# A change to a kernel

A Trainium2 kernel in raw Bass. Each change is traced through the code before it is run; then its result is given, and at the end why.

## The inputs

The reference program's inputs, by name, type and shape:

~~~text
x: float32 [6250, 128]
src: int32 [106250]
dst: int32 [106250]
edge_attr_64: float32 [106250, 64]
edge_weight: float32 [106250]
L0_gnn_W1: float32 [128, 192]
L0_gnn_b1: float32 [128]
L0_gnn_W2: float32 [128, 128]
L0_gnn_b2: float32 [128]
L0_gnn_Wih: float32 [384, 128]
L0_gnn_bih: float32 [384]
L0_gnn_Whh: float32 [384, 128]
L0_gnn_bhh: float32 [384]
L1_gnn_W: float32 [128, 128]
L1_gnn_bias: float32 [128]
L2_gnn_W: float32 [128, 128]
L2_gnn_b: float32 [128]
L2_gnn_prelu_w: float32 [1]
L3_gnn_W1: float32 [128, 256]
L3_gnn_b1: float32 [256]
L3_gnn_W2: float32 [256, 256]
L3_gnn_b2: float32 [256]
L3_gnn_W3: float32 [256, 128]
L3_gnn_b3: float32 [128]
~~~

## The kernel

This version passes the check below. Parts that the changes do not touch are left out, as marked.

~~~python
from contextlib import ExitStack
import concourse.bass as bass
from concourse import mybir
P = 128
N = 6250
E = 106250
FD = 128
ED = 64
HID = 256
NB = (N + P - 1) // P
NP = NB * P
TS = 16
PT = TS // 2
STEPS = -(-E // (P * TS))
T = STEPS * TS
# ... lines 16 to 22 left out
CB = 7
CHUNKS = NB // CB
# ... lines 25 to 28 left out
I32 = mybir.dt.int32
# ... lines 30 to 32 left out
AX = mybir.AxisListType
def free_at_first(eng, *sems):
    for sem in sems:
        eng.sem_inc(sem, 1)
class Chain:
    def __init__(self, eng, sem):
        self.eng, self.sem, self.n = eng, sem, 0
    def step(self, ins):
        self.n += 1
        ins.then_inc(self.sem, 1)
        self.eng.wait_ge(self.sem, self.n)
def wait_apart(eng, sem, value, passed):
    eng.wait_ge(sem, value)
    eng.sem_inc(passed, 1)
def per_row(col, n):
    return col.unsqueeze(2).to_broadcast([col.shape[0], col.shape[1], n])
def per_block(row, k):
    return row.unsqueeze(1).to_broadcast([row.shape[0], k, row.shape[1]])
def build(nc, a, out):
    with ExitStack() as ctx:
        def sb(name, shape, dt=F32, c=ctx):
            return c.enter_context(nc.sbuf_tensor(name, shape, dt))
        phase_sems = []
        def sem(name):
            phase_sems.append(nc.alloc_semaphore(name=name))
            return phase_sems[-1]
# ... lines 59 to 67 left out
        iota_row = sb("iota_row", [P, P])
        ident = sb("ident", [P, P])
        ones = sb("ones", [P, P])
# ... lines 71 to 90 left out
        w1xT = sb("w1xT", [P, FD])
# ... lines 92 to 100 left out
        prelu = biases[:, 3 * FD + 2 * HID:3 * FD + 2 * HID + 1]
# ... lines 102 to 104 left out
        with ExitStack() as c:
# ... lines 106 to 117 left out
            ps_rep = c.enter_context(nc.psum_tensor("ps_rep", [P, 2, 1024], F32))
# ... lines 119 to 122 left out
            with nc.Block() as block:
                @block.sync
                def _(sp):
                    sp.dma_start(rows_i[:], a["dst_rows"]).then_inc(rows_in, 16)
                    sp.dma_start(src_i[:], a["src_cols"]).then_inc(edges_in, 16)
                    sp.dma_start(dst_i[:], a["dst_cols"]).then_inc(edges_in, 16)
                    sp.dma_start(weight[:], a["w_cols"]).then_inc(edges_in, 16)
# ... lines 130 to 132 left out
                    for to, name in loads:
                        sp.dma_start(to[:], a[name]).then_inc(weights_in, 16)
                    sp.wait_ge(edges_in, 48)
                    sp.wait_ge(weights_in, 16 * len(loads))
# ... lines 137 to 141 left out
                def _(dve):
                    chain = Chain(dve, a_dve)
                    nc.vector.memset(ones[:], 1.0).then_inc(ones_done, 1)
# ... lines 145 to 152 left out
                    for q, v in enumerate((lo, hi)):
                        nc.vector.tensor_tensor(diag[:, q], per_block(ident[:], TR // P), per_row(v[:], P),
                                                ALU.mult).then_inc(diags_done, 1)
# ... lines 156 to 159 left out
                    chain.step(nc.vector.tensor_tensor(local0[:], span[:], rep[:, 0, 0:T], ALU.subtract))
                    chain.step(nc.vector.tensor_copy(first0[:], rep[0:1, 0, :]))
                    chain.step(nc.vector.tensor_tensor(span[:], rep[:, 1, 0:T], rep[:, 0, 0:T], ALU.subtract))
                    chain.step(nc.vector.tensor_reduce(span_m[:], span[:], AX.X, ALU.max))
# ... lines 164 to 167 left out
                    chain.step(nc.vector.tensor_scalar(span_m[:], span_m[:], 1.0, None, ALU.add))
# ... lines 169 to 174 left out
                def _(pe):
                    pe.wait_ge(ones_done, 1)
                    pe.wait_ge(diags_done, 2)
                    for q in range(2):
                        for b in range(TR // P):
                            mm = nc.tensor.matmul(ps_rep[:, q, b * P:(b + 1) * P], ones[:], diag[:, q, b, :],
                                                  start=True, stop=True)
                    mm.then_inc(rep_done, 1)
                    pe.wait_ge(weights_in, 16 * 12)
                    nc.tensor.matmul(ps_w[:, 0, 0:3 * FD], w2[:], wihT[:], start=True, stop=True)
                    nc.tensor.matmul(ps_w[:, 1, 0:3 * FD], b2r[:], wihT[:], start=True, stop=True).then_inc(wmul_done, 1)
        with ExitStack() as c:
            src_blk = sb("src_blk", [P, T], F32, c)
# ... lines 188 to 209 stand in the diff
                col = sb("col", [P, 1], F32, c2)
                col_i = sb("col_i", [P, 1], I32, c2)
                tile_i = sb("tile_i", [NB, GTR], I32, c2)
                tile_f = sb("tile_f", [NB, GTR], F32, c2)
# ... lines 214 to 220 stand in the diff
                xt_in = sem("xt_in")
# ... lines 222 to 232 stand in the diff
                    @block.sync
                    def _(sp):
                        sp.dma_start(xT[:], a["x_feat"]).then_inc(xt_in, 16)
                        sp.wait_ge(holes_set, 2)
                        sp.dma_start(groups.rearrange("(p t) w -> p (t w)", p=P),
                                     holes[:].rearrange("p t w -> p (t w)")).then_inc(holes_out, 16)
                        sp.wait_ge(holes_out, 16)
                        sp.wait_ge(xt_in, 16)
                    @block.gpsimd
                    def _(pool):
                        nc.gpsimd.memset(holes[:, :, 0], HOLE).then_inc(holes_set, 1)
# ... lines 244 to 257 stand in the diff
                        for idx, blk, row in ((src_i, src_blk, src_row), (dst_i, dst_blk, dst_row)):
                            chain.step(nc.vector.tensor_scalar(before_i[:], idx[:], 7, None, ALU.arith_shift_right))
# ... lines 260 to 266 left out
                        chain.step(nc.vector.tensor_copy(tile_f[:], tile_i[:]))
                        chain.step(nc.vector.tensor_scalar(tri[:], iota_row[:], col[:, 0:1], None, ALU.is_gt))
# ... lines 269 to 275 stand in the diff
                                nc.vector.tensor_tensor(in_blk[:, h], per_block(iota_row[:, 0:NB], TS),
                                                        per_row(src_blk[:, bass.ds(t0, TS)], NB),
                                                        ALU.is_equal).then_inc(blk_ready[h], 1)
                            for h in range(2):
                                t0 = i * (2 * TS) + h * TS
                                dve.wait_ge(blk_counted[h], i + 1)
                                nc.vector.tensor_copy(count[:, bass.ds(t0, TS)],
                                                      ps_cnt[0:NB, h, 0:TS]).then_inc(counts_read[h], 1)
                        for h in range(2):
                            dve.wait_ge(counts_read[h], PSTEPS // 2 + 1)
                        chain.step(nc.vector.tensor_tensor_scan(upto[:], ones_t[:], count[:], 0.0, ALU.mult, ALU.add))
                        chain.step(nc.vector.tensor_scalar(size[:, 0:1], upto[:, T - 1:T], float(P - 1), None, ALU.add))
# ... lines 288 to 293 left out
                        chain.step(nc.vector.tensor_tensor(size[:, 3:4], size[:, 2:3], size[:, 1:2], ALU.add))
                        nc.vector.tensor_scalar(ended[:], tile_f[:], size[:, 3:4], None,
# ... lines 296 to 326 stand in the diff
                            for h in range(2):
                                pe.wait_ge(blk_ready[h], i + 1)
                                pe.wait_ge(counts_read[h], i + 1)
                                for t in range(TS):
                                    mm = nc.tensor.matmul(ps_cnt[0:NB, h, t:t + 1], in_blk[:, h, t, :], ones_b[:],
                                                          start=True, stop=True)
                                mm.then_inc(blk_counted[h], 1)
# ... lines 334 to 336 left out
                        pe.wait_ge(ended_ready, 1)
                        for q in range(2):
# ... lines 339 to 354 stand in the diff
                deg_src = sb("deg_src", [P, 2, PT, P], BF16, c2)
                deg_dst = sb("deg_dst", [P, 2, PT, 2, P], F32, c2)
                blk_src = sb("blk_src", [P, 2, PT, NB], BF16, c2)
                blk_dst = sb("blk_dst", [P, 2, PT, NB], F32, c2)
                deg_t = sb("deg_t", [NB, 3, P], F32, c2)
                deg = sb("deg", [P, 4, NB], F32, c2)
                zero = sb("zero", [P, 2 * P], F32, c2)
                p_sb = sb("p_sb", [P, NB, FD], F32, c2)
                ps_src = c2.enter_context(nc.psum_tensor("ps_src", [P, 512], F32))
# ... lines 364 to 369 stand in the diff
                hots_ready = [sem(f"hots_ready{h}") for h in range(2)]
                hots_used = [sem(f"hots_used{h}") for h in range(2)]
                deg_done, degt_ready, degT_done = sem("deg_done"), sem("degt_ready"), sem("degT_done")
                zero_set, deg_cleared = sem("zero_set"), sem("deg_cleared")
                p_mul, p_read, p_out, root_in, root_out = sem("p_mul"), sem("p_read"), sem("p_out"), sem("root_in"), sem("root_out")
                passed = sem("passed_put")
                PG = [(j, min(4, NB - j)) for j in range(0, NB, 4)]
                with nc.Block() as block:
                    @block.gpsimd
                    def _(pool):
                        with pool.Fori(0, STEPS) as i:
                            for h in range(2):
                                wait_apart(pool, put_ready[h], i * 2 + 2, passed)
                                for t in range(PT):
                                    pool.indirect_dma_start(
                                        groups, bass.IndirectOffsetOnAxis(idx_buf[:, h, t:t + 1].bitcast(U32), 0),
                                        rec_buf[:, h, t, :], None).then_inc(put[h], 16)
                        for h in range(2):
                            pool.wait_ge(put[h], 16 * PT * STEPS)
                    @block.scalar
# ... lines 390 to 396 stand in the diff
                        with act.Fori(1, STEPS) as i:
                            for h in range(2):
                                act.wait_ge(put[h], i * (16 * PT))
# ... lines 400 to 403 left out
                    def _(sp):
                        sp.wait_ge(p_read, len(PG))
                        sp.dma_start(p_table.rearrange("(b p) f -> p b f", p=P), p_sb[:]).then_inc(p_out, 16)
                        sp.wait_ge(p_out, 16)
# ... lines 408 to 420 stand in the diff
                                nc.vector.tensor_tensor(deg_src[:, h], per_block(iota_row[:], PT),
                                                        per_row(src_row[:, bass.ds(t0, PT)], P),
                                                        ALU.is_equal).then_inc(hots_ready[h], 1)
                                nc.vector.tensor_tensor(blk_src[:, h], per_block(iota_row[:, 0:NB], PT),
                                                        per_row(src_blk[:, bass.ds(t0, PT)], NB),
                                                        ALU.is_equal).then_inc(hots_ready[h], 1)
                                nc.vector.tensor_tensor(blk_dst[:, h], per_block(iota_row[:, 0:NB], PT),
                                                        per_row(dst_blk[:, bass.ds(t0, PT)], NB),
                                                        ALU.is_equal).then_inc(hots_ready[h], 1)
                                nc.vector.tensor_tensor(deg_dst[:, h, :, 0, :], per_block(iota_row[:], PT),
                                                        per_row(dst_row[:, bass.ds(t0, PT)], P),
                                                        ALU.is_equal).then_inc(deg_eq, 1)
                                dve.wait_ge(deg_eq, i * 2 + (h + 1))
# ... lines 434 to 439 stand in the diff
                            "b (q r) -> b q r", r=P)).then_inc(degt_ready, 1)
                        dve.wait_ge(degT_done, 1)
                        chain.step(nc.vector.tensor_copy(indeg[:], ps_deg[:, NB:2 * NB]))
                        chain.step(nc.vector.tensor_scalar(deg[:, 1, :], indeg[:], 1.0, None, ALU.add))
                        chain.step(nc.vector.tensor_tensor(deg[:, 0, :], deg[:, 1, :], ps_deg[:, 0:NB], ALU.add))
                        chain.step(nc.vector.tensor_scalar(deg[:, 2, :], ps_deg[:, 2 * NB:3 * NB], 1.0, None, ALU.add))
# ... lines 446 to 450 left out
                        chain.step(nc.vector.reciprocal(dis2[:], deg[:, 1, :]))
                        chain.step(nc.vector.reciprocal(dis3[:], deg[:, 2, :]))
# ... lines 453 to 470 stand in the diff
                                    nc.tensor.matmul(ps_src[0:NB, 0:P], blk_src[:, h, t, :], deg_src[:, h, t, :],
                                                     start=False, stop=False)
                                    mm = nc.tensor.matmul(ps_dst[0:NB, 0:2 * P], blk_dst[:, h, t, :],
                                                          deg_dst[:, h, t].rearrange("p q r -> p (q r)"),
                                                          start=False, stop=False)
# ... lines 476 to 481 stand in the diff
                        mm.then_inc(degT_done, 1)
        clear_sems()
        x = sb("x", [P, NB, FD])
        acc = sb("acc", [P, 2, NP + W])
        def sparse_pass(name, table, F, idx, local_src, first_src, tiles, TH, win, weights=None, rounds=True,
                        messages=None, loads=()):
            K = F // P
            steps = tiles // (2 * TH)
            with ExitStack() as c:
                ring = sb(f"ring_{name}", [P, 2, TH, F], F32, c)
                idx_buf = sb(f"idx_buf_{name}", [P, 2, TH], I32, c)
                hot = sb(f"hot_{name}", [P, 2, TH, win], F32, c)
                pa = c.enter_context(nc.psum_tensor(f"pa_{name}", [P, 2, max(512, TH * K * win)], F32))
                if messages:
                    edge = sb(f"edge_{name}", [ED + 1, 2, TH * P], F32, c)
                    msg = sb(f"msg_{name}", [P, 2, TH, FD], F32, c)
                    pm = c.enter_context(nc.psum_tensor(f"pm_{name}", [P, 2, TH * FD], F32))
# ... lines 499 to 518 left out
                with nc.Block() as block:
# ... lines 520 to 556 left out
                    if messages:
                        @block.sync
                        def _(sp):
                            for to, what in loads:
                                sp.dma_start(to, what).then_inc(loaded, 16)
                            def a_round(v):
                                with sp.Fori(0, steps) as i:
                                    done = v * steps + i
                                    for h in range(2):
                                        sp.wait_ge(pre_done[h], done + 1)
# ... lines 567 to 569 left out
                            if loads:
                                sp.wait_ge(loaded, 16 * len(loads))
                    @block.tensor
                    def _(pe):
                        free_at_first(pe, *summed)
                        def edge_part(done, h):
                            pe.wait_ge(edge_in[h], done * 16 + 16)
                            pe.wait_ge(pre_done[h], done + 1)
                            for t in range(TH):
                                mm = nc.tensor.matmul(pm[:, h, t * FD:(t + 1) * FD], edge[:, h, t * P:(t + 1) * P],
                                                      w1eT[:], start=True, stop=True)
                            mm.then_inc(edge_mul[h], 1)
                        def sum_part(done, h):
# ... lines 583 to 588 left out
                            rows = msg if messages else ring
                            for t in range(TH):
                                for k in range(K):
                                    at = (t * K + k) * win
                                    mm = nc.tensor.matmul(pa[:, h, at:at + win], rows[:, h, t, k * P:(k + 1) * P],
                                                          hot[:, h, t, :], start=True, stop=True)
                            mm.then_inc(summed[h], 1)
# ... lines 596 to 612 left out
                    def _(dve):
                        free_at_first(dve, *added, *(pre_done if messages else []))
                        setup = 0
                        if rounds:
                            nc.vector.tensor_scalar(local[:], local0[:], float(W), None, ALU.add).then_inc(round_set, 1)
                            nc.vector.tensor_scalar(first[:], first0[:], float(-W), None, ALU.add).then_inc(round_set, 1)
# ... lines 619 to 622 left out
                        def a_round(v):
# ... lines 624 to 632 left out
                            def one_hots(i, h):
                                done = v * steps + i
                                t0 = i * (2 * TH) + h * TH
# ... lines 636 to 642 left out
                                nc.vector.tensor_tensor(hot[:, h], hot[:, h],
                                                        per_row(weights[:, bass.ds(t0, TH)], win),
                                                        ALU.mult).then_inc(hot_ready[h], 1)
                            def message_sum(i, h):
# ... lines 647 to 649 left out
                                nc.vector.tensor_tensor(msg[:, h].rearrange("p t f -> p (t f)"), pm[:, h],
                                                        ring[:, h].rearrange("p t f -> p (t f)"),
                                                        ALU.add).then_inc(pre_done[h], 1)
                            def add_sums(i, h):
                                done = v * steps + i
                                t0 = i * (2 * TH) + h * TH
# ... lines 656 to 659 left out
                                for t in range(TH):
                                    to = acc[:, 0:K, bass.ds(ats[t], win)]
                                    add = nc.vector.tensor_tensor(
                                        to, to, pa[:, h, t * K * win:(t + 1) * K * win].rearrange(
                                            "p (k n) -> p k n", k=K), ALU.add)
                                    if t < TH - 1:
                                        add.then_inc(add_chain, 1)
                                        dve.wait_ge(add_chain, done * (2 * (TH - 1)) + (h * (TH - 1) + t + 1))
                                    else:
                                        add.then_inc(added[h], 1)
                            if messages:
# ... lines 671 to 674 left out
                                with dve.Fori(1, steps) as i:
# ... lines 676 to 682 left out
                            else:
                                with dve.Fori(0, steps) as i:
# ... lines 685 to 687 left out
                                        add_sums(i, h)
                        loops(dve, a_round)
        def dense(name, F, weights, kind, dis_in, bias, dis_out, table, last=False, xT=None):
# ... lines 691 to 697 stand in the diff
                po = c.enter_context(nc.psum_tensor(f"po_{name}", [P, nbuf, CB * F if kind != "gru" else 512], F32))
# ... lines 699 to 707 stand in the diff
                        for ch in range(CHUNKS):
                            for b in range(CB):
                                j = ch * CB + b
                                s = slice(j * P, (j + 1) * P)
                                if kind == "gru":
                                    n = ch * CB + b
                                    if n >= 2:
                                        pe.wait_ge(conv_read, n - 1)
                                    o = po[:, n % 2, :]
                                    for cols, terms in (
                                            (slice(0, 2 * FD), [(xT[:, s], whhT[:, 0:2 * FD]),
                                                                (acc[:, 0, s], wcT[:, 0:2 * FD])]),
                                            (slice(2 * FD, 3 * FD), [(acc[:, 0, s], wcT[:, 2 * FD:])]),
                                            (slice(3 * FD, 4 * FD), [(xT[:, s], whhT[:, 2 * FD:])])):
                                        nc.tensor.matmul(o[:, cols], ones[0:1, :], gru_bias[:, cols],
                                                         start=True, stop=False)
                                        for q, (node_part, w) in enumerate(terms):
                                            mm = nc.tensor.matmul(o[:, cols], node_part, w, start=False,
                                                                  stop=(q == len(terms) - 1))
                                    mm.then_inc(conv_done, 1)
                                else:
                                    if ch and b == 0:
                                        pe.wait_ge(conv_read, ch)
                                    for q, (w, k) in enumerate(weights):
                                        mm = nc.tensor.matmul(po[:, 0, b * F:(b + 1) * F], acc[:, k, s], w,
                                                              start=(q == 0), stop=(q == len(weights) - 1))
                            if kind != "gru":
                                mm.then_inc(conv_done, 1)
                            if not last:
                                pe.wait_ge(rows_ready, ch + 1)
                                for q, (k, b0, n) in enumerate(TP):
                                    m = ch * len(TP) + q
                                    if m >= 2:
# ... lines 741 to 747 stand in the diff
                        n_in = 0
                        for ch in range(CHUNKS):
                            def ask(fn):
                                nonlocal n_in
                                n_in += 1
                                act.wait_ge(act_in, n_in)
                                fn().then_inc(act_out, 1)
                            if kind == "gru":
# ... lines 756 to 762 stand in the diff
                                    act.wait_ge(turned, ch * len(TP) + q + 1)
                                    nc.scalar.copy(acc[:, k, (ch * CB + b0) * P:(ch * CB + b0 + n) * P],
                                                   pt[:, (ch * len(TP) + q) % 2, 0:n * P]).then_inc(turned_read, 1)
                    @block.sync
                    def _(sp):
                        for ch in range(CHUNKS):
# ... lines 769 to 785 stand in the diff
                        n_ask = 0
                        def ask(ins):
                            nonlocal n_ask
                            n_ask += 1
                            ins.then_inc(act_in, 1)
                            dve.wait_ge(act_out, n_ask)
                        V = nc.vector
# ... lines 793 to 801 stand in the diff
                                for b in range(CB):
                                    n = ch * CB + b
                                    dve.wait_ge(conv_done, n + 1)
                                    V.scalar_tensor_tensor(out=t1[:, b, :], in0=bv[:], scalar=indeg[:, n:n + 1],
                                                           in1=po[:, n % 2, :], op0=ALU.mult, op1=ALU.add
                                                           ).then_inc(conv_read, 1)
                                dve.wait_ge(conv_read, (ch + 1) * CB)
                                r, z, i_n, h_n = (t1[:, :, q * FD:(q + 1) * FD] for q in range(4))
                                n_ask += 1
                                chain.step(V.tensor_copy(small[:, 0, :], dis_out[:, js]))
                                V.tensor_copy(small[:, 1, :], dis_out[:, js]).then_inc(act_in, 1)
                                dve.wait_ge(act_out, n_ask)
                                chain.step(V.tensor_tensor(h_n, h_n, r, ALU.mult))
                                ask(V.tensor_tensor(i_n, i_n, h_n, ALU.add))
# ... lines 816 to 851 stand in the diff
            sparse_pass("l0", p_table, FD, src_i, local, first_i, T, 8, W, messages=a["edge_feat"],
                        loads=[(xT2[:], a["x_feat"]), (x[:], a["x_nodes"])])
            gb = sb("gb", [1, 3 * FD], F32, c)
            again_in, gb_done = sem("again_in"), sem("gb_done")
            with nc.Block() as block:
                @block.sync
                def _(sp):
                    sp.dma_start(gru_bias[:, 0:3 * FD], a["bih"]).then_inc(again_in, 16)
                    sp.dma_start(gb[:], a["bhh"]).then_inc(again_in, 16)
                    sp.wait_ge(again_in, 32)
                @block.vector
                def _(dve):
                    dve.wait_ge(again_in, 32)
                    nc.vector.tensor_tensor(gru_bias[:, 0:2 * FD], gru_bias[:, 0:2 * FD], gb[:, 0:2 * FD],
                                            ALU.add).then_inc(gb_done, 1)
                    nc.vector.tensor_copy(gru_bias[:, 3 * FD:], gb[:, 2 * FD:]).then_inc(gb_done, 1)
                    dve.wait_ge(gb_done, 2)
            dense("l0", FD, None, "gru", None, None, dis1, tables[0], xT=xT2)
        with ExitStack() as c:
            rec_rows = sb("rec_rows", [P, GTR // P, P, 2], F32, c)
            ps_g = c.enter_context(nc.psum_tensor("ps_g", [P, 2, 1024], F32))
            rec_in, rec_turned, rec_read = sem("rec_in"), sem("rec_turned"), sem("rec_read")
            with nc.Block() as block:
                @block.sync
                def _(sp):
                    sp.dma_start(rec_rows[:].rearrange("p b e w -> p b (e w)"),
                                 groups.rearrange("(b p e) w -> p b (e w)", p=P, e=P)).then_inc(rec_in, 16)
                @block.tensor
                def _(pe):
                    pe.wait_ge(rec_in, 16)
                    for q in range(2):
                        for b in range(GTR // P):
                            mm = nc.tensor.transpose(ps_g[:, q, b * P:(b + 1) * P], rec_rows[:, b, :, q], ident[:])
                        mm.then_inc(rec_turned, 1)
# ... lines 886 to 952 left out
~~~

## The check

Each version is built for the chip and then run in the instruction-level simulator with its race detector on. The run must end, and the outputs must be finite and agree with the reference within bounds. A version can fail by a data race, a semaphore race, a deadlock, NaN or inf, wrong values, a read of memory that it has not written, or a refusal by the build. The simulator fills memory that was never written with NaN and refuses most reads of bytes that still belong to an earlier tile.

## Change 1, to the kernel above

~~~diff
--- before.py
+++ after.py
@@ -188,22 +188,19 @@
             src_row = sb("src_row", [P, T], F32, c)
             dst_blk = sb("dst_blk", [P, T], F32, c)
             dst_row = sb("dst_row", [P, T], F32, c)
-            place_i = sb("place_i", [P, T], I32, c)
+            place = sb("place", [P, T], F32, c)
             record = sb("record", [P, T, 2], F32, c)
             xT = sb("xT", [P, NP], F32, c)
             before_i = sb("before_i", [P, T], I32, c)
+            tri_b = sb("tri_b", [P, P], BF16, c)
+            in_blk = sb("in_blk", [P, 2, TS, NB], BF16, c)
+            pre = sb("pre", [NB, T], F32, c)
             with ExitStack() as c2:
                 tri = sb("tri", [P, P], F32, c2)
-                tri_b = sb("tri_b", [P, P], BF16, c2)
                 ones_b = sb("ones_b", [P, 1], BF16, c2)
                 holes = sb("holes", [P, GTR, 2], F32, c2)
-                in_blk = sb("in_blk", [P, 2, TS, NB], BF16, c2)
-                spread = sb("spread", [NB, 2, PT, NB], F32, c2)
-                picked = sb("picked", [P, 2, PT, NB], F32, c2)
-                place = sb("place", [P, T], F32, c2)
                 count = sb("count", [NB, T], F32, c2)
                 upto = sb("upto", [NB, T], F32, c2)
-                pre = sb("pre", [NB, T], F32, c2)
                 ones_t = sb("ones_t", [NB, T], F32, c2)
                 size = sb("size", [NB, 4], F32, c2)
                 size_i = sb("size_i", [NB, 3], I32, c2)
@@ -214,7 +211,6 @@
                 ended = sb("ended", [NB, GTR], F32, c2)
                 g_first = sb("g_first", [1, GTR], F32, c2)
                 ps_cnt = c2.enter_context(nc.psum_tensor("ps_cnt", [P, 2, 512], F32))
-                ps_pos = c2.enter_context(nc.psum_tensor("ps_pos", [P, 2, 512], F32))
                 ps_map = c2.enter_context(nc.psum_tensor("ps_map", [P, 2, 512], F32))
                 ps_base = c2.enter_context(nc.psum_tensor("ps_base", [P, 512], F32))
                 b_dve, holes_out, holes_set, b_iota = sem("b_dve"), sem("holes_out"), sem("holes_set"), sem("b_iota")
@@ -222,11 +218,6 @@
                 blk_ready = [sem(f"blk_ready{h}") for h in range(2)]
                 blk_counted = [sem(f"blk_counted{h}") for h in range(2)]
                 counts_read = [sem(f"counts_read{h}") for h in range(2)]
-                place_ready = [sem(f"place_ready{h}") for h in range(2)]
-                place_mul = [sem(f"place_mul{h}") for h in range(2)]
-                place_read = [sem(f"place_read{h}") for h in range(2)]
-                pick_done, pre_ready = sem("pick_done"), sem("pre_ready")
-                spread_ready = [sem(f"spread_ready{h}") for h in range(2)]
                 size_ready, base_done, ended_ready, map_done = sem("size_ready"), sem("base_done"), sem("ended_ready"), sem("map_done")
                 PSTEPS = T // TS
                 with nc.Block() as block:
@@ -244,14 +235,6 @@
                         nc.gpsimd.memset(holes[:, :, 1], 0.0).then_inc(holes_set, 1)
                         nc.gpsimd.iota(tile_i[:], [[P, GTR]], base=0, channel_multiplier=0).then_inc(b_iota, 1)
                         nc.gpsimd.iota(col_i[:], [[1, 1]], base=0, channel_multiplier=1).then_inc(b_iota, 1)
-                        free_at_first(pool, *place_mul)
-                        pool.wait_ge(pre_ready, 1)
-                        with pool.Fori(0, PSTEPS) as i:
-                            for h in range(2):
-                                pool.wait_ge(place_mul[h], i + 1)
-                                nc.gpsimd.tensor_tensor(spread[:, h], per_block(ident[0:NB, 0:NB], PT),
-                                                        per_row(pre[:, bass.ds(i * TS + h * PT, PT)], NB),
-                                                        ALU.mult).then_inc(spread_ready[h], 1)
                     @block.vector
                     def _(dve):
                         chain = Chain(dve, b_dve)
@@ -269,7 +252,7 @@
                         chain.step(nc.vector.tensor_copy(tri_b[:], tri[:]))
                         chain.step(nc.vector.memset(ones_b[:], 1.0))
                         chain.step(nc.vector.memset(ones_t[:], 1.0))
-                        free_at_first(dve, *counts_read, *place_read)
+                        free_at_first(dve, *counts_read)
                         with dve.Fori(0, PSTEPS // 2) as i:
                             for h in range(2):
                                 t0 = i * (2 * TS) + h * TS
@@ -296,31 +279,12 @@
                                                 ALU.is_ge).then_inc(ended_ready, 1)
                         chain.step(nc.vector.tensor_tensor(pre[:], upto[:], count[:], ALU.subtract))
                         chain.step(nc.vector.tensor_scalar(pre[:], pre[:], size[:, 2:3], None, ALU.add))
-                        dve.sem_inc(pre_ready, 1)
                         dve.wait_ge(map_done, 1)
                         for q in range(2):
                             chain.step(nc.vector.tensor_scalar(g_first[:, q * (GTR // 2):(q + 1) * (GTR // 2)],
                                                                ps_map[0:1, q, 0:GTR // 2], float(NB - 1), float(P),
                                                                ALU.min, ALU.mult))
                         chain.step(nc.vector.tensor_copy(g_first_i[:], g_first[:]))
-                        with dve.Fori(0, PSTEPS) as i:
-                            for h in range(2):
-                                t0 = i * TS + h * PT
-                                nc.vector.tensor_tensor(in_blk[:, h, 0:PT], per_block(iota_row[:, 0:NB], PT),
-                                                        per_row(src_blk[:, bass.ds(t0, PT)], NB),
-                                                        ALU.is_equal).then_inc(place_ready[h], 1)
-                            for h in range(2):
-                                t0 = i * TS + h * PT
-                                dve.wait_ge(place_mul[h], i + 2)
-                                nc.vector.tensor_tensor(picked[:, h], in_blk[:, h, 0:PT],
-                                                        ps_pos[:, h, 0:PT * NB].rearrange("p (t b) -> p t b", b=NB),
-                                                        ALU.mult).then_inc(pick_done, 1)
-                                dve.wait_ge(pick_done, i * 2 + (h + 1))
-                                nc.vector.tensor_reduce(place[:, bass.ds(t0, PT)], picked[:, h], AX.X,
-                                                        ALU.add).then_inc(place_read[h], 1)
-                        for h in range(2):
-                            dve.wait_ge(place_read[h], PSTEPS + 1)
-                        chain.step(nc.vector.tensor_copy(place_i[:], place[:]))
                     @block.tensor
                     def _(pe):
                         with pe.Fori(0, PSTEPS // 2) as i:
@@ -339,16 +303,6 @@
                             mm = nc.tensor.matmul(ps_map[:, q, 0:GTR // 2], ones[0:NB, :],
                                                   ended[:, q * (GTR // 2):(q + 1) * (GTR // 2)], start=True, stop=True)
                         mm.then_inc(map_done, 1)
-                        with pe.Fori(0, PSTEPS) as i:
-                            for h in range(2):
-                                pe.wait_ge(place_ready[h], i + 1)
-                                pe.wait_ge(spread_ready[h], i + 1)
-                                pe.wait_ge(place_read[h], i + 1)
-                                nc.tensor.matmul(ps_pos[:, h, 0:PT * NB], tri_b[:],
-                                                 in_blk[:, h, 0:PT].rearrange("p t b -> p (t b)"), start=True, stop=False)
-                                nc.tensor.matmul(ps_pos[:, h, 0:PT * NB], ones[0:NB, :],
-                                                 spread[:, h].rearrange("p t b -> p (t b)"), start=False,
-                                                 stop=True).then_inc(place_mul[h], 1)
             with ExitStack() as c2:
                 idx_buf = sb("idx_buf", [P, 2, PT], I32, c2)
                 rec_buf = sb("rec_buf", [P, 2, PT, 2], F32, c2)
@@ -364,6 +318,13 @@
                 ps_dst = c2.enter_context(nc.psum_tensor("ps_dst", [P, 512], F32))
                 ps_deg = c2.enter_context(nc.psum_tensor("ps_deg", [P, 512], F32))
                 ps_p = c2.enter_context(nc.psum_tensor("ps_p", [P, 2, 512], F32))
+                spread = sb("spread", [NB, 2, PT, NB], F32, c2)
+                picked = sb("picked", [P, 2, PT, NB], F32, c2)
+                ps_pos = c2.enter_context(nc.psum_tensor("ps_pos", [P, 2, 512], F32))
+                place_ready = [sem(f"place_ready{h}") for h in range(2)]
+                place_mul = [sem(f"place_mul{h}") for h in range(2)]
+                place_read = [sem(f"place_read{h}") for h in range(2)]
+                pick_done = sem("pick_done")
                 put = [sem(f"put{h}") for h in range(2)]
                 put_ready = [sem(f"put_ready{h}") for h in range(2)]
                 c_dve, c_pe, deg_eq = sem("c_dve"), sem("c_pe"), sem("deg_eq")
@@ -390,7 +351,8 @@
                     def _(act):
                         def fill(i, h):
                             t0 = i * TS + h * PT
-                            nc.scalar.copy(idx_buf[:, h, :], place_i[:, bass.ds(t0, PT)]).then_inc(put_ready[h], 1)
+                            act.wait_ge(place_read[h], i + 2)
+                            nc.scalar.copy(idx_buf[:, h, :], place[:, bass.ds(t0, PT)]).then_inc(put_ready[h], 1)
                             nc.scalar.copy(rec_buf[:, h], record[:, bass.ds(t0, PT), :]).then_inc(put_ready[h], 1)
                         for h in range(2):
                             fill(0, h)
@@ -408,13 +370,27 @@
                     @block.vector
                     def _(dve):
                         chain = Chain(dve, c_dve)
-                        for q, (j, n) in enumerate(PG):
-                            dve.wait_ge(p_mul, q + 1)
-                            nc.vector.tensor_copy(p_sb[:, j:j + n, :], ps_p[:, q % 2, 0:n * FD].rearrange(
-                                "p (b f) -> p b f", f=FD)).then_inc(p_read, 1)
+                        free_at_first(dve, *place_read)
                         nc.vector.memset(zero[:], 0.0).then_inc(zero_set, 1)
                         dve.wait_ge(zero_set, 1)
                         with dve.Fori(0, STEPS) as i:
+                            for h in range(2):
+                                t0 = i * TS + h * PT
+                                nc.vector.tensor_tensor(in_blk[:, h, 0:PT], per_block(iota_row[:, 0:NB], PT),
+                                                        per_row(src_blk[:, bass.ds(t0, PT)], NB),
+                                                        ALU.is_equal).then_inc(place_ready[h], 1)
+                                nc.vector.tensor_tensor(spread[:, h], per_block(ident[0:NB, 0:NB], PT),
+                                                        per_row(pre[:, bass.ds(t0, PT)], NB),
+                                                        ALU.mult).then_inc(place_ready[h], 1)
+                            for h in range(2):
+                                t0 = i * TS + h * PT
+                                dve.wait_ge(place_mul[h], i + 1)
+                                nc.vector.tensor_tensor(picked[:, h], in_blk[:, h, 0:PT],
+                                                        ps_pos[:, h, 0:PT * NB].rearrange("p (t b) -> p t b", b=NB),
+                                                        ALU.mult).then_inc(pick_done, 1)
+                                dve.wait_ge(pick_done, i * 2 + (h + 1))
+                                nc.vector.tensor_reduce(place[:, bass.ds(t0, PT)], picked[:, h], AX.X,
+                                                        ALU.add).then_inc(place_read[h], 1)
                             for h in range(2):
                                 t0 = i * TS + h * PT
                                 dve.wait_ge(hots_used[h], i + 1)
@@ -434,6 +410,10 @@
                                 nc.vector.tensor_tensor(deg_dst[:, h, :, 1, :], deg_dst[:, h, :, 0, :],
                                                         per_row(weight[:, bass.ds(t0, PT)], P),
                                                         ALU.mult).then_inc(hots_ready[h], 1)
+                        for q, (j, n) in enumerate(PG):
+                            dve.wait_ge(p_mul, q + 1)
+                            nc.vector.tensor_copy(p_sb[:, j:j + n, :], ps_p[:, q % 2, 0:n * FD].rearrange(
+                                "p (b f) -> p b f", f=FD)).then_inc(p_read, 1)
                         dve.wait_ge(deg_done, 1)
                         nc.vector.tensor_copy(deg_t[:, 0, :], ps_src[0:NB, 0:P]).then_inc(degt_ready, 1)
                         nc.vector.tensor_copy(deg_t[:, 1:3, :], ps_dst[0:NB, 0:2 * P].rearrange(
@@ -453,18 +433,19 @@
                         chain.step(nc.vector.tensor_tensor(dis3[:], dis3[:], deg[:, 3, :], ALU.mult))
                     @block.tensor
                     def _(pe):
-                        for q, (j, n) in enumerate(PG):
-                            if q >= 2:
-                                pe.wait_ge(p_read, q - 1)
-                            for b in range(n):
-                                mm = nc.tensor.matmul(ps_p[:, q % 2, b * FD:(b + 1) * FD],
-                                                      xT[:, (j + b) * P:(j + b + 1) * P], w1xT[:], start=True, stop=True)
-                            mm.then_inc(p_mul, 1)
                         free_at_first(pe, *hots_used)
                         pe.wait_ge(zero_set, 1)
                         nc.tensor.matmul(ps_src[0:NB, 0:P], zero[:, 0:NB], zero[:, 0:P], start=True, stop=False)
                         nc.tensor.matmul(ps_dst[0:NB, 0:2 * P], zero[:, 0:NB], zero[:], start=True, stop=False)
                         with pe.Fori(0, STEPS) as i:
+                            for h in range(2):
+                                pe.wait_ge(place_ready[h], i * 2 + 2)
+                                pe.wait_ge(place_read[h], i + 1)
+                                nc.tensor.matmul(ps_pos[:, h, 0:PT * NB], tri_b[:],
+                                                 in_blk[:, h, 0:PT].rearrange("p t b -> p (t b)"), start=True, stop=False)
+                                nc.tensor.matmul(ps_pos[:, h, 0:PT * NB], ones[0:NB, :],
+                                                 spread[:, h].rearrange("p t b -> p (t b)"), start=False,
+                                                 stop=True).then_inc(place_mul[h], 1)
                             for h in range(2):
                                 pe.wait_ge(hots_ready[h], i * 4 + 4)
                                 for t in range(PT):
@@ -476,6 +457,13 @@
                                 mm.then_inc(hots_used[h], 1)
                         nc.tensor.matmul(ps_src[0:NB, 0:P], zero[:, 0:NB], zero[:, 0:P], start=False, stop=True)
                         nc.tensor.matmul(ps_dst[0:NB, 0:2 * P], zero[:, 0:NB], zero[:], start=False, stop=True).then_inc(deg_done, 1)
+                        for q, (j, n) in enumerate(PG):
+                            if q >= 2:
+                                pe.wait_ge(p_read, q - 1)
+                            for b in range(n):
+                                mm = nc.tensor.matmul(ps_p[:, q % 2, b * FD:(b + 1) * FD],
+                                                      xT[:, (j + b) * P:(j + b + 1) * P], w1xT[:], start=True, stop=True)
+                            mm.then_inc(p_mul, 1)
                         pe.wait_ge(degt_ready, 2)
                         for q in range(3):
                             mm = nc.tensor.transpose(ps_deg[:, q * NB:(q + 1) * NB], deg_t[:, q, :], ident[0:NB, 0:NB])
@@ -691,7 +679,7 @@
             Kn = F // P
             with ExitStack() as c:
                 width = 4 * FD if kind == "gru" else F
-                y = sb(f"y_{name}", [P, CB, F], F32, c)
+                y2 = sb(f"y_{name}", [P, 2, CB, F], F32, c)
                 t1 = sb(f"t1_{name}", [P, CB, width], F32, c)
                 small = sb(f"small_{name}", [P, 4, CB], F32, c)
                 nbuf = 2 if kind == "gru" else 1
@@ -699,9 +687,9 @@
                 pt = c.enter_context(nc.psum_tensor(f"pt_{name}", [P, 2, 512], F32))
                 conv_done, conv_read, d_dve = sem(f"conv_done_{name}"), sem(f"conv_read_{name}"), sem(f"d_dve_{name}")
                 act_in, act_out, rows_ready = sem(f"act_in_{name}"), sem(f"act_out_{name}"), sem(f"rows_ready_{name}")
-                rows_out, turned, turned_read = sem(f"rows_out_{name}"), sem(f"turned_{name}"), sem(f"turned_read_{name}")
+                rows_out = [sem(f"rows_out_{name}{q}") for q in range(2)]
+                turned, turned_read = sem(f"turned_{name}"), sem(f"turned_read_{name}")
                 TP = [(k, q, min(4, CB - q)) for k in range(Kn) for q in range(0, CB, 4)]
-                rows = y if not last else None
                 with nc.Block() as block:
                     @block.tensor
                     def _(pe):
@@ -741,7 +729,7 @@
                                         pe.wait_ge(turned_read, m - 1)
                                     for b in range(n):
                                         mm = nc.tensor.transpose(pt[:, m % 2, b * P:(b + 1) * P],
-                                                                 y[:, b0 + b, k * P:(k + 1) * P], ident[:])
+                                                                 y2[:, ch % 2, b0 + b, k * P:(k + 1) * P], ident[:])
                                     mm.then_inc(turned, 1)
                     @block.scalar
                     def _(act):
@@ -756,7 +744,7 @@
                                 ask(lambda: nc.scalar.activation(t1[:, :, 0:2 * FD], t1[:, :, 0:2 * FD], ACT.Sigmoid))
                                 ask(lambda: nc.scalar.activation(t1[:, :, 2 * FD:3 * FD], t1[:, :, 2 * FD:3 * FD], ACT.Tanh))
                             if kind != "hidden":
-                                ask(lambda: nc.scalar.activation(t1[:, :, 0:FD], y[:], ACT.Square))
+                                ask(lambda: nc.scalar.activation(t1[:, :, 0:FD], y2[:, ch % 2], ACT.Square))
                                 ask(lambda: nc.scalar.activation(small[:, 2, :], small[:, 1, :], ACT.Sqrt))
                             if not last:
                                 for q, (k, b0, n) in enumerate(TP):
@@ -769,17 +757,18 @@
                             js = slice(ch * CB, (ch + 1) * CB)
                             sp.wait_ge(rows_ready, ch + 1)
                             if not last:
-                                sp.dma_start(table.rearrange("(b p) f -> p b f", p=P)[:, js, :], y[:]
-                                             ).then_inc(rows_out, 16)
+                                sp.dma_start(table.rearrange("(b p) f -> p b f", p=P)[:, js, :], y2[:, ch % 2]
+                                             ).then_inc(rows_out[ch % 2], 16)
                             elif ch < CHUNKS - 1:
                                 sp.dma_start(out[ch * CB * P:(ch + 1) * CB * P, :].rearrange("(b p) f -> p b f", p=P),
-                                             x[:, js, :]).then_inc(rows_out, 16)
+                                             x[:, js, :]).then_inc(rows_out[ch % 2], 16)
                             else:
                                 full = N // P
                                 sp.dma_start(out[ch * CB * P:full * P, :].rearrange("(b p) f -> p b f", p=P),
-                                             x[:, ch * CB:full, :]).then_inc(rows_out, 16)
-                                sp.dma_start(out[full * P:N, :], x[0:N - full * P, full, :]).then_inc(rows_out, 16)
-                        sp.wait_ge(rows_out, 16 * (CHUNKS + last))
+                                             x[:, ch * CB:full, :]).then_inc(rows_out[ch % 2], 16)
+                                sp.dma_start(out[full * P:N, :], x[0:N - full * P, full, :]).then_inc(rows_out[ch % 2], 16)
+                        sp.wait_ge(rows_out[0], 16 * ((CHUNKS + 1) // 2 + last))
+                        sp.wait_ge(rows_out[1], 16 * (CHUNKS // 2))
                     @block.vector
                     def _(dve):
                         chain = Chain(dve, d_dve)
@@ -793,9 +782,10 @@
                         for ch in range(CHUNKS):
                             js = slice(ch * CB, (ch + 1) * CB)
                             xc = x[:, js, :]
-                            if ch and not last:
-                                dve.wait_ge(rows_out, 16 * ch)
-                                dve.wait_ge(turned, ch * len(TP))
+                            y = y2[:, ch % 2]
+                            if ch >= 2 and not last:
+                                dve.wait_ge(rows_out[ch % 2], 16 * (ch // 2))
+                                dve.wait_ge(turned, (ch - 1) * len(TP))
                             if ch and last:
                                 dve.wait_ge(rows_ready, ch)
                             if kind == "gru":
@@ -816,36 +806,36 @@
                                 chain.step(V.tensor_tensor(h_n, xc, i_n, ALU.subtract))
                                 chain.step(V.tensor_tensor(h_n, h_n, z, ALU.mult))
                                 chain.step(V.tensor_tensor(h_n, h_n, i_n, ALU.add))
-                                chain.step(V.tensor_tensor(y[:], h_n, xc, ALU.add))
+                                chain.step(V.tensor_tensor(y, h_n, xc, ALU.add))
                             else:
                                 dve.wait_ge(conv_done, ch + 1)
-                                V.tensor_tensor(y[:], po[:, 0, :].rearrange("p (b f) -> p b f", f=F),
+                                V.tensor_tensor(y, po[:, 0, :].rearrange("p (b f) -> p b f", f=F),
                                                 per_row(dis_in[:, js], F), ALU.mult).then_inc(conv_read, 1)
                                 dve.wait_ge(conv_read, ch + 1)
-                                chain.step(V.tensor_tensor(y[:], y[:], per_block(bias, CB), ALU.add))
+                                chain.step(V.tensor_tensor(y, y, per_block(bias, CB), ALU.add))
                                 if kind in ("relu", "hidden"):
-                                    chain.step(V.tensor_scalar(y[:], y[:], 0.0, None, ALU.max))
+                                    chain.step(V.tensor_scalar(y, y, 0.0, None, ALU.max))
                                 if kind == "prelu":
-                                    chain.step(V.tensor_scalar(t1[:], y[:], 0.0, prelu, ALU.min, ALU.mult))
-                                    chain.step(V.scalar_tensor_tensor(out=y[:], in0=y[:], scalar=0.0, in1=t1[:],
+                                    chain.step(V.tensor_scalar(t1[:], y, 0.0, prelu, ALU.min, ALU.mult))
+                                    chain.step(V.scalar_tensor_tensor(out=y, in0=y, scalar=0.0, in1=t1[:],
                                                                       op0=ALU.max, op1=ALU.add))
                                 if kind != "hidden":
-                                    chain.step(V.tensor_tensor(y[:], y[:], xc, ALU.add))
+                                    chain.step(V.tensor_tensor(y, y, xc, ALU.add))
                             if kind != "hidden":
                                 s_sum, s_var, s_root, s_inv = (small[:, q, :] for q in range(4))
-                                chain.step(V.tensor_reduce(s_sum, y[:], AX.X, ALU.add))
+                                chain.step(V.tensor_reduce(s_sum, y, AX.X, ALU.add))
                                 chain.step(V.tensor_scalar(s_sum, s_sum, 1.0 / FD, None, ALU.mult))
-                                ask(V.tensor_tensor(y[:], y[:], per_row(s_sum, FD), ALU.subtract))
+                                ask(V.tensor_tensor(y, y, per_row(s_sum, FD), ALU.subtract))
                                 chain.step(V.tensor_reduce(s_var, t1[:, :, 0:FD], AX.X, ALU.add))
                                 ask(V.tensor_scalar(s_var, s_var, 1.0 / FD, EPS, ALU.mult, ALU.add))
                                 chain.step(V.reciprocal(s_inv, s_root))
-                                norm = V.tensor_tensor(xc, y[:], per_row(s_inv, FD), ALU.mult)
+                                norm = V.tensor_tensor(xc, y, per_row(s_inv, FD), ALU.mult)
                                 if last:
                                     norm.then_inc(rows_ready, 1)
                                 else:
                                     chain.step(norm)
                             if not last:
-                                V.tensor_tensor(y[:], y[:] if kind == "hidden" else xc, per_row(dis_out[:, js], F),
+                                V.tensor_tensor(y, y if kind == "hidden" else xc, per_row(dis_out[:, js], F),
                                                 ALU.mult).then_inc(rows_ready, 1)
         with ExitStack() as c:
             xT2 = sb("xT2", [P, NP], F32, c)
~~~

### Trace

1. The hunks, in the diff's order.
 - Setup: `place` (F32) takes over from `place_i`; `tri_b`, `in_blk` and `pre` move to the outer stack; `spread`, `picked` and `ps_pos` leave the counting block.
 - Counting block: the pool spread loop, the DVE pick loop, the PE position loop and their semaphores (`pre_ready`, `spread_ready` among them) are removed.
 - Put block: `spread`, `picked`, `ps_pos` and the place semaphores are added. `fill` waits on `place_read` and casts `place`. The DVE and PE loops gain the place work, and the `p_sb`/`ps_p` loops move after the loop.
 - Dense: `y` becomes two-slot `y2`, `rows_out` becomes two semaphores, and the DVE guard starts at `ch >= 2`.

2. Constants. NB = 49, NP = 6272, STEPS = 52, T = 832, TS = 16, PT = 8, PSTEPS = 52, CB = CHUNKS = 7. PSTEPS equals STEPS, so the moved loop covers the same t0 = i*16 + h*8, from 0 to 824.

3. Who writes the bytes that cross blocks? `tri_b` comes from `chain.step(nc.vector.tensor_copy(tri_b[:], tri[:]))`, and `pre` from two chained steps; each step waits for completion before the block ends. Both now sit on the outer stack, so no phase-c tile takes their bytes. `src_blk`, `src_row`, `record` and `xT` were already there. `xT` is covered by `sp.wait_ge(xt_in, 16)`. `ident` and `ones` are kernel-wide.

4. Does removing `dve.sem_inc(pre_ready, 1)` leave a waiter? Its only waiter was the removed pool loop. In the counting block `counts_read` is still freed by `free_at_first(dve, *counts_read)`. Nothing printed still names `place_i`.

5. Place handshake, trip 0. `free_at_first(dve, *place_read)` sets each to 1. DVE writes `in_blk[:, h, 0:PT]` and `spread[:, h]`, two increments, so `place_ready[h]` = 2. PE waits `i * 2 + 2` = 2 and `place_read >= 1`, then raises `place_mul[h]` to 1. DVE waits `i + 1` = 1; this semaphore has no free increment now, and the wait was lowered from i + 2 accordingly. The multiply raises `pick_done`, waited at 1 then 2, and the reduce raises `place_read[h]` to 2. Trip 25: place_ready 52, place_mul 26, pick_done 51 and 52, place_read 27. Trip 51: 104, 52, 103 and 104, 53. All agree.

6. Can DVE overwrite operands that PE still reads? At trip 1 it writes `in_blk[:, h]` and `spread[:, h]`; trip 0 waited `place_mul[h] >= 1`, attached to the second matmul. The Trainium skill's TensorE page states that matmuls complete in program order, so the first is done too. The multiply's own read of `in_blk` is closed by `pick_done`.

7. Can `picked[:, h]` be overwritten under the previous reduce? Trip 1's multiply waits `place_mul[h] >= 2`; that matmul waited `place_read[h] >= 2`, which the trip 0 reduce raised. The same wait protects `ps_pos[:, h]` from rewriting during the read, and the two halves are separate 2 KiB banks (8 * 49 = 392 columns). Closed.

8. Does `fill` read `place` too early? At i = 0 it waits 2, met by the free increment plus the first reduce; at i = 51 it waits 53. Every increment of `place_read[h]` comes from DVE in queue order, so no other increment can meet the wait early. The ScalarE copy from F32 to I32 converts the same whole numbers that the removed DVE copy converted. `idx_buf` reuse keeps `act.wait_ge(put[h], i * (16 * PT))`.

9. Could the merged loops lock? PE order per trip is place h=0, 1, then hots h=0, 1; DVE order is place writes, place reads, then hot writes, in the same sequence. The hot writes wait `hots_used[h] >= i + 1`, raised by the preceding trip or by the free increment. `hots_ready` still counts 4 per trip, since its lines are unchanged.

10. The moved p loops. After the loop PE issues the `deg_done` matmul, then 13 groups; DVE runs 13 copies before waiting on `deg_done`. PE waits `p_read >= q - 1` for q >= 2, and DVE waits `p_mul >= q + 1`. Both advance, then degt_ready and degT_done follow. PE writes `ps_p` while nobody reads `ps_src`, or DVE reads `ps_src` while PE is waiting on `degt_ready`; the banks differ anyway.

11. PSUM room: ps_src, ps_dst, ps_deg, ps_p (2), ps_pos (2) make 7 of 8 banks. The open groups in `ps_src` and `ps_dst` are not cleared by the `ps_pos` start flag, because the PSUM page confines that clear to one bank.

12. SBUF room. Phase c gains 3136 (spread) + 3136 (picked) + 256 + 3136 + 3328 = 12,992 bytes, with `x` (25,088) and `acc` (over 50,176) not yet allocated. Dense gains 3584, or 7168 for F = 256. The full total cannot be formed, but phase c lies below the largest of the later phases that fitted.

13. Operand legality. Spread moves from pool to DVE with SBUF operands starting at partition 0. The pick multiply has one PSUM input. Both are allowed.

14. Dense slots. At ch = 2 DVE waits `rows_out[0] >= 16` (chunk 0) and `turned >= len(TP)` (chunk 0's transposes). At ch = 3, `rows_out[1] >= 16` and 2*len(TP); at ch = 6, `rows_out[0] >= 48` (chunks 0, 2, 4) and 5*len(TP). Each covers exactly the slot's last user. Does a semaphore carry two DMAs in flight? Chunk 2's DMA needs `rows_ready` 3, after DVE saw chunk 0's 16, so no. End waits: 16 * (4 + last) and 48. For the last layer chunk 6 issues two DMAs on slot 0, giving 80.

15. Did the dropped ch = 1 waits protect anything else? `t1` and `small` are fenced by `act_out` and the chain; `po` by `conv_read`; `xc` is a new slice. ACT's wait for `turned` of chunk ch needs only PE, which needs `rows_ready`, already raised. The square reads `y2[:, ch % 2]`, the slot DVE bound to `y`, after `act_in`.

16. No fault was found. The riskiest new access is the scalar read of `place` while DVE is still filling later columns, closed by `act.wait_ge(place_read[h], i + 2)`. The next riskiest is the early reuse of `y2`, closed by the split `rows_out` counts. The expectation is that the version passes; the residue is unseen lines and total space.

Verdict before the run: it passes the check (chance of passing: 88 in 100).

### Result

The version passed the check.

## Why change 1 passed

A near version failed with a semaphore race:

~~~text
SemaphoreRace: SP (I-2451) increments semaphore 132:rows_out_l0 from 16 to 32 and is not ordered after DVE (I-2559)'s wait for it >= 16, which can be met by SP (I-2449) (incremented it to 16) and also by this update: on hardware the wait may pass after either.
~~~

From that version to this one:

~~~diff
--- before.py
+++ after.py
@@ -688,5 +688,6 @@
                 conv_done, conv_read, d_dve = sem(f"conv_done_{name}"), sem(f"conv_read_{name}"), sem(f"d_dve_{name}")
                 act_in, act_out, rows_ready = sem(f"act_in_{name}"), sem(f"act_out_{name}"), sem(f"rows_ready_{name}")
-                rows_out, turned, turned_read = sem(f"rows_out_{name}"), sem(f"turned_{name}"), sem(f"turned_read_{name}")
+                rows_out = [sem(f"rows_out_{name}{q}") for q in range(2)]
+                turned, turned_read = sem(f"turned_{name}"), sem(f"turned_read_{name}")
                 TP = [(k, q, min(4, CB - q)) for k in range(Kn) for q in range(0, CB, 4)]
                 with nc.Block() as block:
@@ -758,14 +759,15 @@
                             if not last:
                                 sp.dma_start(table.rearrange("(b p) f -> p b f", p=P)[:, js, :], y2[:, ch % 2]
-                                             ).then_inc(rows_out, 16)
+                                             ).then_inc(rows_out[ch % 2], 16)
                             elif ch < CHUNKS - 1:
                                 sp.dma_start(out[ch * CB * P:(ch + 1) * CB * P, :].rearrange("(b p) f -> p b f", p=P),
-                                             x[:, js, :]).then_inc(rows_out, 16)
+                                             x[:, js, :]).then_inc(rows_out[ch % 2], 16)
                             else:
                                 full = N // P
                                 sp.dma_start(out[ch * CB * P:full * P, :].rearrange("(b p) f -> p b f", p=P),
-                                             x[:, ch * CB:full, :]).then_inc(rows_out, 16)
-                                sp.dma_start(out[full * P:N, :], x[0:N - full * P, full, :]).then_inc(rows_out, 16)
-                        sp.wait_ge(rows_out, 16 * (CHUNKS + last))
+                                             x[:, ch * CB:full, :]).then_inc(rows_out[ch % 2], 16)
+                                sp.dma_start(out[full * P:N, :], x[0:N - full * P, full, :]).then_inc(rows_out[ch % 2], 16)
+                        sp.wait_ge(rows_out[0], 16 * ((CHUNKS + 1) // 2 + last))
+                        sp.wait_ge(rows_out[1], 16 * (CHUNKS // 2))
                     @block.vector
                     def _(dve):
@@ -783,5 +785,5 @@
                             y = y2[:, ch % 2]
                             if ch >= 2 and not last:
-                                dve.wait_ge(rows_out, 16 * (ch - 1))
+                                dve.wait_ge(rows_out[ch % 2], 16 * (ch // 2))
                                 dve.wait_ge(turned, (ch - 1) * len(TP))
                             if ch and last:
~~~

`y2` lets chunk 1's output DMA be issued before DVE waits, at chunk 2, for chunk 0's DMA to finish. The passing version gives each slot its own semaphore: `.then_inc(rows_out[ch % 2], 16)` and `dve.wait_ge(rows_out[ch % 2], 16 * (ch // 2))`. At ch = 2 the wait is `rows_out[0] >= 16`. Only chunk 0 can meet it: chunk 2's DMA needs `rows_ready` at 3, which DVE raises after that wait.

The near version used one `rows_out` with `16 * (ch - 1)`, also 16 at ch = 2. SP needs only `rows_ready` at 2 to issue chunk 1's DMA, which DVE raised before waiting. The message shows this: SP (I-2451) takes the count from 16 to 32, unordered after DVE (I-2559)'s wait; I-2449 and I-2451 are likely the DMAs of chunks 0 and 1. `turned` covers only the transposes, not the DMA.

The deciding rule is the message's and the Trainium skill's DMA page: two DMAs in flight on one semaphore can fill each other's count, so a wait that counts only one of them needs a semaphore per in-flight slot. By that page the near version could overwrite `y2[:, 0]` under chunk 0's DMA on a chip (not run). The kernel before the change waited for `16 * ch`, every DMA issued so far, which left no ambiguity.

The trace in hindsight. The forecast was right. Step 14 decided it: it counted the split `rows_out` waits and asked whether two DMAs share a semaphore.

Step 14's "so no" is false for the last layer: the DVE wait is under `not last`, so slot 0's DMAs may be in flight together. Only the final wait, 16 * (4 + 1) = 80 for all five, makes that harmless.

Step 15's "which needs rows_ready, already raised" is false: DVE raises it after the reciprocal, `norm` and last multiply that follow the last `act_out`. PE also waits `turned_read`. No cycle results.

Step 12 compared phase c with later phases without a full total; the result settles that it builds.

To carry over. When a buffer drained by DMA gains a second slot, check whether the next slot's DMA can be issued before the wait for the earlier one; if so, and if its increment is not ordered after the earlier DMA's increments either, a wait on one shared semaphore that does not count it is ambiguous, and each slot needs its own.
